# Attention phase: query-max row written straight from the max tile by one DMA, transposing matmul and row copy removed, output accumulators split over two PSUM banks

A Trainium2 kernel in raw Bass, reviewed for correctness before it was run.

## The reference

~~~python
import numpy as np
import jax
import jax.numpy as jnp
def _softmax(x, axis=-1):
    return jax.nn.softmax(x, axis=axis)
def _gelu(x):
    return jax.nn.gelu(x, approximate=True)
def _silu(x):
    return jax.nn.silu(x)
def _sigmoid(x):
    return jax.nn.sigmoid(x)
def _layernorm(x, axis=-1, eps=1e-05):
    m = jnp.mean(x, axis=axis, keepdims=True)
    v = jnp.var(x, axis=axis, keepdims=True)
    return (x - m) / jnp.sqrt(v + eps)
def _scatter_add(tgt, idx, src, axis=0):
    return tgt.at[idx].add(src)
def _segment_sum(src, seg, n):
    return jax.ops.segment_sum(src, seg, n)
kernel_name = 'mk_xattn_ffn_d1_seqx_r4_076a68'
def setup_inputs(seed: int=0):
    np.random.seed(seed)
    _w = jnp.asarray
    def _rec_inputs():
        import jax
        import jax.numpy as jnp
        _rk = jax.random.key(seed)
        x = -0.0005207 + 1.001 * jax.random.normal(jax.random.fold_in(_rk, 1), (4, 512, 1024), jnp.float32)
        _lenS = 512 - jax.random.randint(jax.random.fold_in(_rk, 7), (4,), 0, max(1, 512 // 4) + 1, jnp.int32)
        _lenS2 = 64 - jax.random.randint(jax.random.fold_in(_rk, 8), (4,), 0, max(1, 64 // 4) + 1, jnp.int32)
        _ctx_4096P = jax.random.normal(jax.random.fold_in(_rk, 11), (4, 16, 1024), jnp.float32)
        _ctx_4096c = jax.random.dirichlet(jax.random.fold_in(_rk, 511), 0.3 * jnp.ones((16,), jnp.float32), (4, 64))
        _ctx_4096t = jnp.einsum('bsk,bkd->bsd', _ctx_4096c, _ctx_4096P)
        _ctx_4096t = _ctx_4096t * jax.lax.rsqrt(jnp.mean(jnp.square(_ctx_4096t)) + 1e-12) * 0.953939
        ctx_4096 = -0.00010331 + 0.999899 * (_ctx_4096t + 0.3 * jax.random.normal(jax.random.fold_in(_rk, 611), (4, 64, 1024), jnp.float32))
        return (x, ctx_4096)
    x, ctx_4096 = _rec_inputs()
    def _L0_xattn_setup():
        import jax, jax.numpy as jnp
        import numpy as np
        B, Q, D = (8, 64, 1024)
        CTX = 1024
        H, KV, HD = (16, 4, 96)
        G = H // KV
        key = jax.random.key(seed)
        ks = jax.random.split(key, 6)
        s = 0.02
        return {'latents': jax.random.normal(ks[0], (B, Q, D), jnp.float32), 'context': jax.random.normal(ks[1], (B, CTX, D), jnp.float32), 'Wq': jax.random.normal(ks[2], (H * HD, D), jnp.float32) * s, 'Wk': jax.random.normal(ks[3], (KV * HD, D), jnp.float32) * s, 'Wv': jax.random.normal(ks[4], (KV * HD, D), jnp.float32) * s, 'Wo': jax.random.normal(ks[5], (D, H * HD), jnp.float32) * s}
    _L0_xattn_all = _L0_xattn_setup()
    _L0_xattn_in = {k: v for k, v in _L0_xattn_all.items() if k in ('Wq', 'Wk', 'Wv', 'Wo')}
    del _L0_xattn_all
    def _L0_ffn_setup():
        import jax, jax.numpy as jnp
        import numpy as np
        HID, INT, LAT, NE, K = (1024, 2048, 512, 8, 2)
        LN_EPS = 1e-05
        def _layernorm(x, gamma, beta):
            mu = jnp.mean(x, axis=-1, keepdims=True)
            var = jnp.var(x, axis=-1, keepdims=True)
            return (x - mu) * jax.lax.rsqrt(var + LN_EPS) * gamma + beta
        key = jax.random.key(seed)
        ks = jax.random.split(key, 8)
        s = lambda d: 1.0 / np.sqrt(d)
        return {'hidden_states': jax.random.normal(ks[0], (4, 512, HID), jnp.float32), 'gate_w': jax.random.normal(ks[1], (HID, NE), jnp.float32) * s(HID), 'up_w': jax.random.normal(ks[2], (HID, INT), jnp.float32) * s(HID), 'down_w': jax.random.normal(ks[3], (INT, HID), jnp.float32) * s(INT), 'fc1_w': jax.random.normal(ks[4], (HID, LAT), jnp.float32) * s(HID), 'fc2_w': jax.random.normal(ks[5], (LAT, HID), jnp.float32) * s(LAT), 'expert_w': jax.random.normal(ks[6], (LAT, LAT), jnp.float32), 'ln_gamma': jnp.ones((HID,), jnp.float32), 'ln_beta': jnp.zeros((HID,), jnp.float32)}
    _L0_ffn_all = _L0_ffn_setup()
    _L0_ffn_in = {k: v for k, v in _L0_ffn_all.items() if k in ('gate_w', 'up_w', 'down_w', 'fc1_w', 'fc2_w', 'expert_w', 'ln_gamma', 'ln_beta')}
    del _L0_ffn_all
    return {'x': x, 'ctx_4096': ctx_4096, 'L0_xattn_Wq': _L0_xattn_in['Wq'], 'L0_xattn_Wk': _L0_xattn_in['Wk'], 'L0_xattn_Wv': _L0_xattn_in['Wv'], 'L0_xattn_Wo': _L0_xattn_in['Wo'], 'L0_ffn_gate_w': _L0_ffn_in['gate_w'], 'L0_ffn_up_w': _L0_ffn_in['up_w'], 'L0_ffn_down_w': _L0_ffn_in['down_w'], 'L0_ffn_fc1_w': _L0_ffn_in['fc1_w'], 'L0_ffn_fc2_w': _L0_ffn_in['fc2_w'], 'L0_ffn_expert_w': _L0_ffn_in['expert_w'], 'L0_ffn_ln_gamma': _L0_ffn_in['ln_gamma'], 'L0_ffn_ln_beta': _L0_ffn_in['ln_beta']}
def reference(x, ctx_4096, L0_xattn_Wq, L0_xattn_Wk, L0_xattn_Wv, L0_xattn_Wo, L0_ffn_gate_w, L0_ffn_up_w, L0_ffn_down_w, L0_ffn_fc1_w, L0_ffn_fc2_w, L0_ffn_expert_w, L0_ffn_ln_gamma, L0_ffn_ln_beta):
    import jax
    import jax.numpy as jnp
    def _L0_xattn_ref(latents, context, Wq, Wk, Wv, Wo):
        import jax, jax.numpy as jnp
        import numpy as np
        B, Q, D = (8, 64, 1024)
        CTX = 1024
        H, KV, HD = (16, 4, 96)
        G = H // KV
        b, q_len, _ = latents.shape
        hidden = jnp.concatenate([context, latents], axis=1)
        s_len = hidden.shape[1]
        q = (latents @ Wq.T).reshape(b, q_len, H, HD)
        k = (hidden @ Wk.T).reshape(b, s_len, KV, HD)
        v = (hidden @ Wv.T).reshape(b, s_len, KV, HD)
        q = q.transpose(0, 2, 1, 3).reshape(b, KV, G, q_len, HD)
        k = k.transpose(0, 2, 1, 3)
        v = v.transpose(0, 2, 1, 3)
        scale = 1.0 / jnp.sqrt(jnp.asarray(HD, q.dtype))
        scores = jnp.einsum('bkgqd,bksd->bkgqs', q, k) * scale
        attn = jax.nn.softmax(scores.astype(jnp.float32), axis=-1).astype(q.dtype)
        out = jnp.einsum('bkgqs,bksd->bkgqd', attn, v)
        out = out.reshape(b, H, q_len, HD).transpose(0, 2, 1, 3).reshape(b, q_len, H * HD)
        return out @ Wo.T
    def _L0_ffn_ref(hidden_states, gate_w, up_w, down_w, fc1_w, fc2_w, expert_w, ln_gamma, ln_beta):
        import jax, jax.numpy as jnp
        import numpy as np
        HID, INT, LAT, NE, K = (1024, 2048, 512, 8, 2)
        LN_EPS = 1e-05
        def _layernorm(x, gamma, beta):
            mu = jnp.mean(x, axis=-1, keepdims=True)
            var = jnp.var(x, axis=-1, keepdims=True)
            return (x - mu) * jax.lax.rsqrt(var + LN_EPS) * gamma + beta
        logits = jnp.einsum('bsh,he->bse', hidden_states, gate_w)
        routing_weights, selected_experts = jax.lax.top_k(logits, K)
        h = jax.nn.relu(jnp.einsum('bsh,hi->bsi', hidden_states, up_w)) ** 2
        shared_out = jnp.einsum('bsi,ih->bsh', h, down_w)
        x_latent = jnp.einsum('bsh,hl->bsl', hidden_states, fc1_w)
        expert_out = jnp.einsum('bsl,lm->bsm', x_latent, expert_w)
        moe_out = expert_out * jnp.sum(routing_weights, axis=-1, keepdims=True)
        routed_out = jnp.einsum('bsl,lh->bsh', moe_out, fc2_w)
        return _layernorm(shared_out + routed_out, ln_gamma, ln_beta)
    x = x + _L0_xattn_ref(_layernorm(x, axis=-1), ctx_4096, L0_xattn_Wq, L0_xattn_Wk, L0_xattn_Wv, L0_xattn_Wo)
    x = x + _L0_ffn_ref(_layernorm(x, axis=-1), L0_ffn_gate_w, L0_ffn_up_w, L0_ffn_down_w, L0_ffn_fc1_w, L0_ffn_fc2_w, L0_ffn_expert_w, L0_ffn_ln_gamma, L0_ffn_ln_beta)
    return x
_drawn_inputs = setup_inputs
def setup_inputs(seed=0):
    import zlib
    import numpy as np
    out = dict(_drawn_inputs(seed))
    spreads = {'L0_ffn_ln_gamma': (1.0, 0.2), 'L0_ffn_ln_beta': (0.0, 0.1)}
    factors = {'L0_xattn_Wq': 3.514, 'L0_xattn_Wk': 3.568}
    for name, (base, spread) in spreads.items():
        noise = np.random.default_rng([zlib.crc32(name.encode()), seed]).standard_normal(out[name].shape)
        drawn = base * np.exp(spread * noise) if base else spread * noise
        out[name] = jnp.asarray(drawn.astype(out[name].dtype))
    for name, factor in factors.items():
        out[name] = (out[name] * factor).astype(out[name].dtype)
    return out
~~~

## The kernel before

This version passed the check below.

Parts that the change does not touch are left out, as marked.

~~~python
import concourse.bass as bass
from concourse import mybir
from contextlib import ExitStack
def xattn_ffn_kernel(nc, x, ctx, wqkv, wo, gate_w, up_w, down_w, fc1_w, fc2_w, expert_w, gamma, beta, out):
    f32 = mybir.dt.float32
    f32r = mybir.dt.float32r
    ALU = mybir.AluOpType
    ACT = mybir.ActivationFunctionType
    AX = mybir.AxisListType
    P = 128
    B, S, D = x.shape
    C = ctx.shape[2] // B
    T = S + C
    HD = 96
    E = wo.shape[0]
    H = E // HD
    KVE = (wqkv.shape[0] * P - E) // 2
    KV = KVE // HD
    G = H // KV
    F = up_w.shape[0] * P
    L = fc1_w.shape[0] * P
    NE = gate_w.shape[1]
    EPS = 1e-5
    SCALE = float(HD) ** -0.5
    DK = D // P
    ST = S // P
    NT = T // P + 1
    QC, KC = E // P, KVE // P
    FC, LC = F // P, L // P
    NB = S
    assert D == 1024 and S == 512 and C == 64 and NT == 5 and KC == 3 and QC == 12 and G == 4
    def dram(name, shape):
        return nc.dram_tensor(name, shape, f32, kind="Internal").ap()
# ... lines 34 to 36 left out
    r_d = nc.dram_tensor("recip_scratch", (B * E // HD * S,), f32, kind="Internal").ap()
# ... lines 38 to 44 left out
    with es:
        SLOT = 2 * D
        MM = es.enter_context(nc.sbuf_tensor("operands", [P, 22 * SLOT + 1032], f32r))
        SF = es.enter_context(nc.sbuf_tensor("staging", [P, 6656], f32))
        ident = es.enter_context(nc.sbuf_tensor("ident", [P, P], f32))
        sm = es.enter_context(nc.sbuf_tensor("small", [P, 336], f32))
        PS = es.enter_context(nc.psum_tensor("psum", [P, 8, NB], f32))
        def mmf(a, n, p=P, p0=0):
            return MM[p0:p0 + p, a:a + n]
        def raw(ap):
# ... lines 55 to 62 left out
        GW = mmf(22 * SLOT, DK * 2 * NE).rearrange("p (k e) -> p k e", k=DK)
# ... lines 64 to 73 left out
        def sem(name, credit=0):
            s = es.enter_context(nc.semaphore(name))
# ... lines 76 to 79 left out
        idle = es.enter_context(nc.semaphore("idle"))
        def parts3(e, o, lh, ll, rh, rl, first, last):
            e.matmul(o, lh, rh, start=first, stop=False)
            e.matmul(o, lh, rl, start=False, stop=False)
            return e.matmul(o, ll, rh, start=False, stop=last)
        ph_start = sem("constants_ready")
        LN_CHAIN = 18
        rt_ps, nt_ps = PS[:, 7, 0:ST], PS[:, 7, 8:8 + ST]
        nmean = sm[:, 80:84]
        def norm_z(tag, xn, last_free, first=(6, 7), tiles=False):
# ... lines 90 to 111 left out
            def dve_norm(e, b, by_tile=None):
                n = [0]
                def link(ins, last=True):
                    n[0] += 1
                    ins.then_inc(ch, 1)
# ... lines 117 to 156 left out
            def act_scale(e, t):
                e.wait_ge(*past(ch, LN_CHAIN))
                e.wait_ge(*past(cx, (t + 1) // 2))
                e.activation(xn[:, t, :], xn[:, t, :], ACT.Copy, scale=rstd[:, t:t + 1]).then_inc(zn, 1)
            def act_sqrt(e, b, to=rt):
                e.wait_ge(*past(ch, b * LN_CHAIN + 14))
# ... lines 163 to 170 left out
            def act_hi(e, b, k):
# ... lines 172 to 174 left out
                else:
                    last_free(e, b)
                e.activation(zhi[:, k, :], z_bank(b, k), ACT.Copy).then_inc(zh, 1)
            def dve_lo(e, b, k):
                e.wait_ge(*past(zh, b * DK + k + 1))
# ... lines 180 to 206 left out
        XN = SF[:, 0:ST * D].rearrange("p (t d) -> p t d", t=ST)
        BC = B * C
        STG = 4 * D
        GWO = 22 * SLOT
        NR = 5
# ... lines 212 to 222 left out
        FIRST = [("ctx", 0), (QC, 0), ("ctx", 1), ("ctx", 2), (QC, 1), ("ctx", 3)]
        FIRST += [(c, h) for c in range(QC + 1, QC + KC) for h in range(2)]
        FIRST += [(c, h) for h in range(2) for c in range(QC + KC, QC + 2 * KC)]
        NF = len(FIRST)
        BY_DVE, BY_POOL = [*range(10), 12, 13, 14, 15], [10, 11]
        LATER = [(c, h) for c in range(QC) for h in range(2)]
        Q_ACT = 10
# ... lines 230 to 253 left out
        def raw_high(e, n):
            e.wait_ge(*past(r_ld[ring(n)], 16 * ring_use(n) + 16))
            e.activation(raw_parts(n)[0], raw_half(n), ACT.Copy).then_inc(w_hia, 1)
        def raw_low(e, n, done):
            e.wait_ge(*past(w_hia, n + 1))
# ... lines 259 to 271 left out
        C_K = KC * 3
        C_ST = C_K + 8
# ... lines 274 to 323 left out
        def p0_act(e):
            def staged_hi(n):
                e.wait_ge(*past(c_mm, n + 1))
                e.activation(c_stage[n][0], c_bank(n), ACT.Copy).then_inc(c_sh, 1)
            for n in range(5):
                raw_high(e, n)
# ... lines 330 to 371 left out
        RS = 2
        a_st = [sem(f"a_stored{r}", 32) for r in range(RS)]
        A_GROUPS = [[QC, QC + 1, QC + 2]] + [[3 * g, 3 * g + 1, 3 * g + 2] for g in range(QC // 3)]
        NQK = QC + KC
        A_EV = NQK + ST
        a_load, a_load_tile, a_norm, a_center, a_scale_z, a_sqrt, a_pet, a_hi, a_lo, a_zl, a_fr, a_zt = norm_z(
            "a", XN, lambda e, b: e.wait_ge(*past(a_acc, b * A_EV)), (5, 6, 7), True)
        def a_sp(e):
            more = [[13], [14, 15, 16], [17, 18], [19, 20], [21, 22], [23]]
# ... lines 381 to 444 left out
        def a_hi_out(e, b, n):
# ... lines 446 to 448 left out
            e.wait_ge(*past(a_st[r], b * (32 * a_uses(A_EV)[r]) + 32 * (n // RS)))
            e.activation(stage[r][0][:, 0:w], a_bank(n), ACT.Copy, scale=a_scale(n)).then_inc(a_sh, 1)
        def a_lo_out(e, b, n):
            w = NB if n < NQK else KVE
# ... lines 453 to 485 left out
        def a_dve(e):
# ... lines 487 to 498 left out
            with e.Fori(0, B - 1) as b:
                body(b, False)
            body(B - 1, True)
        def a_stored(e, b, n):
            for r in range(RS):
                e.wait_ge(*past(a_st[r], 32 * (b * a_uses(A_EV)[r] + a_uses(n)[r])))
        NG = B * KV
        NH = NG * G
        KT = NT * P
        VW = P
        QB, KB, PB, VB = 0, 4 * SLOT, Z0, Z0 + 2 * NT * S
        WO0 = 6
        qp = [[mmf(QB + (2 * p + i) * G * S, G * S, HD + 1) for i in range(2)] for p in range(2)]
        kp = [[mmf(KB + (2 * p + i) * KT, KT, HD + 1) for i in range(2)] for p in range(2)]
        vp = [[mmf(VB + (2 * p + i) * NT * VW, NT * VW).rearrange("p (j d) -> p j d", j=NT) for i in range(2)] for p in range(2)]
        pt = [[mmf(PB + (2 * j + i) * S, S) for i in range(2)] for j in range(NT)]
        assert QB + 4 * G * S <= KB and KB + 4 * KT <= WO0 * SLOT and VB + 4 * NT * VW + 2 * P <= 22 * SLOT
        pst = [SF[:, r * S:(r + 1) * S] for r in range(3)]
        ou = [SF[:, (3 + r) * S:(4 + r) * S] for r in range(7)] + [SF[:, 12 * S:13 * S]]
        rb = [raw(mmf(GWO + r * S, S, HD)) for r in range(2)]
        s4 = [sm[:, 296 + ST * r:296 + ST * (r + 1)] for r in range(2)]
        r4 = [sm[:, 304 + ST * r:304 + ST * (r + 1)] for r in range(2)]
        wo_raw = SF[:, 5 * D:6 * D]
        rowst = [mmf(VB + 4 * NT * VW + r * P, P, ST) for r in range(2)]
        nm = [mmf(22 * SLOT + 1024 + ST * r, ST) for r in range(2)]
        TH = T // 2
        su, su_first = (PS[:, k:k + 2, :].rearrange("p b n -> p (b n)")[:, NB - TH:NB + TH] for k in (0, 6))
        s_bank = [PS[:, k, :] for k in (3, 4, 5, 7)]
        b_qk = [[sem(f"b_qk_{n}_loaded{p}") for n in ("hi", "lo")] for p in range(2)]
        b_vl = [sem(f"b_v_loaded{p}") for p in range(2)]
        b_cst = sem("b_constants")
        b_S, b_mx = sem("b_max_scores"), sem("b_max", 1)
        b_rt, b_rw = sem("b_row_transposed", 2), sem("b_row_copied", 1)
        b_row = [sem(f"b_row_placed{r}", 16) for r in range(2)]
        b_st, b_ex = sem("b_scores"), sem("b_exp", 3)
        b_lw, b_ad = sem("b_fifth_tile_low_copied"), sem("b_fifth_tile_added")
        b_hia, b_hid = sem("b_hi_by_act"), sem("b_hi_by_dve")
        b_lod, b_lop = sem("b_lo_by_dve", 2), sem("b_lo_by_pool", 3)
        b_pt = sem("b_pv_tile", NT)
        b_oe, b_rcp, b_om = sem("b_o_left", 1), sem("b_recip"), sem("b_o_scaled", 2)
        b_s4 = [sem(f"b_sums_turned{r}") for r in range(2)]
        b_rs = [sem(f"b_recip_stored{r}") for r in range(2)]
        b_bc = [sem(f"b_recip_spread{r}") for r in range(2)]
        b_os = [sem(f"b_o_stored{r}", 16) for r in range(2 * G)]
        wo_ld, wo_hi, wo_lo = sem("wo_loaded"), sem("wo_hi"), sem("wo_lo", 1)
        NI = NG // 2
        NWO = QC // 2
        def head(i, o):
            return i * (2 * G) + o
        def nth(i, o, d):
            return i * (2 * G // d) + o // d
        def sum_row(i, o):
            return r_d[bass.ds(head(i, o) * S, S)]
        def before(i, o, k):
            return (i, o - k) if o >= k else (i - 1, o - k + 2 * G)
        def place(o):
            return (o // G) % 2, o % G
        def b_load_q(e, g, p, i):
            e.dma_start(raw(qp[p][i][0:HD, :]).rearrange("p (h s) -> p h s", h=G),
                        q_d[i][bass.ds(g * (G * HD), G * HD), :].rearrange("(h p) s -> p h s", p=HD)).then_inc(b_qk[p][i], 16)
        def b_load_k(e, g, p, i):
# ... lines 560 to 563 left out
                e.dma_start(raw(vp[p][i][:, 0:ST, 0:HD]),
                            v_d[i][bass.ds(g * T, S), :].rearrange("(j p) d -> p j d", p=P)).then_inc(b_vl[p], 16)
        def b_load_vc(e, g, p):
            for i, to in ((0, vp[p][0][0:C]), (0, vp[p][0][C:P]), (1, vp[p][1][0:C])):
                e.dma_start(raw(to[:, ST, 0:HD]), v_d[i][bass.ds(g * T + S, C), :]).then_inc(b_vl[p], 16)
        def b_sp_eng(e):
            def row_in(i, o):
                p, a = place(o)
                r = o % 2
                e.wait_ge(*past(b_rw, head(i, o) + 1))
                e.sem_inc(idle, 1)
                e.dma_start(raw(qp[p][0][HD:HD + 1, a * S:(a + 1) * S]).rearrange("o (u s) -> o u s", u=ST),
                            raw(rowst[r])).then_inc(b_row[r], 16)
            def turn(i, o):
                r = o % 2
                e.wait_ge(*past(b_oe, head(i, o) + 1))
                e.sem_inc(idle, 1)
                e.dma_start(s4[r], ou[o][HD:HD + 1, :].rearrange("o (p c) -> o p c", c=ST)).then_inc(b_s4[r], 16)
            def put_recip(i, o):
                r = o % 2
                e.wait_ge(*past(b_rcp, head(i, o) + 1))
                e.sem_inc(idle, 1)
                e.dma_start(sum_row(i, o).rearrange("(p c) -> p c", c=ST), r4[r]).then_inc(b_rs[r], 16)
            def spread(i, o):
                r = o % 2
                e.wait_ge(*past(b_rs[r], 16 * nth(i, o, 2) + 16))
                e.sem_inc(idle, 1)
                e.wait_ge(*past(b_om, head(i, o) - 1))
                e.sem_inc(idle, 1)
                e.dma_start(rb[r], sum_row(i, o).partition_broadcast(HD)).then_inc(b_bc[r], 16)
            def store(i, o):
                e.wait_ge(*past(b_om, head(i, o) + 1))
                e.sem_inc(idle, 1)
                e.dma_start(o_d[bass.ds(head(i, o) * HD, HD), :], ou[o][0:HD, :]).then_inc(b_os[o], 16)
            def body(i, last, first=False):
                for hh in range(2 * G):
# ... lines 600 to 619 left out
                    if a == 2 and not (last and p == 1):
                        e.wait_ge(*past(b_pt, g * (G * NT)))
                        e.sem_inc(idle, 1)
                        b_load_vc(e, g + 1, 1 - p)
# ... lines 624 to 661 left out
            store(NI - 1, 2 * G - 1)
        def fill(e, k, ap, value):
            if k:
                e.wait_ge(*past(b_cst, k))
            e.memset(raw(ap), value).then_inc(b_cst, 1)
        def b_pool(e):
            def lo(i, o, j):
                k = {0: 1, 2: 2, 4: 3}[j]
                e.wait_ge(*past(b_hia, head(i, o) * 3 + k))
                if j < ST:
                    e.tensor_tensor(pt[j][1], pst[j // 2], raw(pt[j][0]), ALU.subtract).then_inc(b_lop, 1)
                else:
                    e.tensor_tensor(pt[j][0][C:P], pst[j // 2][0:C], raw(pt[j][0][0:C]), ALU.subtract).then_inc(b_lop, 1)
            def scale(i, o):
                r = o % 2
                e.wait_ge(*past(b_bc[r], 16 * nth(i, o, 2) + 16))
                e.wait_ge(*past(b_oe, head(i, o) + 1))
                e.tensor_tensor(ou[o][0:HD, :], ou[o][0:HD, :], rb[r], ALU.mult).then_inc(b_om, 1)
            def wo_low(i, q, h):
                e.wait_ge(*past(wo_hi, i * 4 + q * 2 + h + 1))
                e.tensor_tensor(wo_part(i, q, D + h * NB), wo_raw[:, h * NB:(h + 1) * NB], raw(wo_part(i, q, h * NB)),
                                ALU.subtract).then_inc(wo_lo, 1)
            def body(i, last, with_wo, first=False):
                for hh in range(2 * G):
# ... lines 686 to 689 left out
                    else:
                        e.wait_ge(*past(b_om, head(i, hh) - 4))
                    lo(i, hh, 4)
                    e.wait_ge(*past(b_lop, head(i, hh) * 3 + 3))
                    if not (last and hh + 1 >= 2 * G):
                        lo(i, hh + 1, 0)
# ... lines 696 to 712 left out
            for p in range(2):
                fill(e, 10 + p * 6, vp[p][0][:, 0:ST, HD:VW], 1.0)
                fill(e, 11 + p * 6, vp[p][0][0:C, ST, HD:VW], 1.0)
                fill(e, 12 + p * 6, vp[p][0][C:P, ST, HD:VW], 1.0)
                fill(e, 13 + p * 6, vp[p][1][:, 0:ST, HD:VW], 0.0)
                fill(e, 14 + p * 6, vp[p][1][0:C, ST, HD:VW], 0.0)
                fill(e, 15 + p * 6, vp[p][1][C:P, ST, :], 0.0)
            e.wait_ge(*past(b_cst, N_CST))
            lo(0, 0, 0)
            lo(0, 0, 2)
            body(0, False, True, True)
            with e.Fori(1, NWO) as i:
                body(i, False, True)
            with e.Fori(NWO, NI - 1) as i:
                body(i, False, False)
            body(NI - 1, True, False)
            for o in range(2 * G - 4, 2 * G - 1):
                scale(NI - 1, o)
            c_units_lo(e, 1, (0, 1))
            scale(NI - 1, 2 * G - 1)
        N_CST = 22
        def wo_part(i, q, off):
            if isinstance(i, int):
                return mmf((WO0 + 2 * i + q) * SLOT + off, NB)
            return MM[:, bass.ds(i * (2 * SLOT) + ((WO0 + q) * SLOT + off), NB)]
        def b_pe_max(e, i, o, u, bank=su):
            p, a = place(o)
            if a == 0 and u == 0:
                e.wait_ge(*past(b_qk[p][0], 32 * nth(i, o, 2 * G) + 32))
            e.wait_ge(*past(b_mx, head(i, o) * ST + u))
            for h in range(2):
                m = e.matmul(bank[:, h * TH:(h + 1) * TH], qp[p][0][0:HD, a * S + u * P:a * S + (u + 1) * P],
                             kp[p][0][0:HD, h * TH:(h + 1) * TH], start=True, stop=True)
            m.then_inc(b_S, 1)
        def b_pe_row(e, i, o):
            e.wait_ge(*past(b_mx, head(i, o) * ST + ST))
            e.wait_ge(*past(b_rw, head(i, o)))
            e.matmul(PS[0:ST, 2, 0:P], nm[o % 2], ident[:].bitcast(f32r), start=True, stop=True).then_inc(b_rt, 1)
        def b_pe_first(e, t, k):
            if t and k % 2:
                b_pe_max(e, 0, t - 1, k // 2, su_first)
            if t > 1 and k == ST:
                b_pe_row(e, 0, t - 2)
        def b_pe(e):
            def st(i, o, j):
                p, a = place(o)
                if j == 0:
                    e.wait_ge(*past(b_row[o % 2], 16 * nth(i, o, 2) + 16))
                    if a == 0:
                        e.wait_ge(*past(b_qk[p][1], 32 * nth(i, o, 2 * G) + 32))
                m = head(i, o)
                if j == 0 or j == 2:
                    e.wait_ge(*past(b_lod, m * 2 + j // 2 - 1))
                else:
                    e.wait_ge(*past(b_ex, m * NT + {1: -2, 3: 0, 4: 1}[j]))
                kh, kl = (t[:, j * P:(j + 1) * P] for t in kp[p])
                qh, ql = (t[:, a * S:(a + 1) * S] for t in qp[p])
                bank = s_bank[(o * NT + j) % 4]
                if j < ST:
                    parts3(e, bank, kh, kl, qh, ql, True, True).then_inc(b_st, 1)
                else:
                    e.matmul(bank, kh, qh, start=True, stop=False)
                    e.matmul(bank, kl, ql, start=False, stop=True).then_inc(b_st, 1)
            def pv(i, o, j):
                p, a = place(o)
                if j == 0:
                    e.wait_ge(*past(b_oe, head(i, o)))
                    if a == 0:
                        e.wait_ge(*past(b_vl[p], 80 * nth(i, o, 2 * G) + 80))
                if j % 2:
                    e.wait_ge(*past(b_lod, head(i, o) * 2 + (j + 1) // 2))
                else:
                    e.wait_ge(*past(b_lop, head(i, o) * 3 + j // 2 + 1))
                v0, v1 = (t[:, j, :] for t in vp[p])
                if j < ST:
                    parts3(e, PS[:, 6, :], v0, v1, pt[j][0], pt[j][1], j == 0, False).then_inc(b_pt, 1)
                else:
                    e.matmul(PS[:, 6, :], v0, pt[j][0], start=False, stop=False)
                    e.matmul(PS[:, 6, :], v1, pt[j][0], start=False, stop=True).then_inc(b_pt, 1)
            def body(i, last):
                for hh in range(2 * G):
                    for j in range(NT):
                        if not (last and hh + 1 >= 2 * G):
                            st(i, hh + 1, j)
                        if not (last and hh + 3 >= 2 * G):
                            if j < ST:
                                b_pe_max(e, i, hh + 3, j)
                            else:
                                b_pe_row(e, i, hh + 3)
                        if last and hh == 2 * G - 1 and j == 0:
                            e.wait_ge(*past(b_mx, NH * ST))
                            e.wait_ge(*past(wo_lo, 2 * QC))
                            c_step(e, 0, 0, 0)
                        pv(i, hh, j)
            e.wait_ge(*past(a_ev, B * A_EV - 2))
            e.wait_ge(*past(b_cst, 10))
            b_pe_row(e, 0, 2)
            for j in range(NT):
                st(0, 0, j)
            e.wait_ge(*past(a_ev, B * A_EV))
            e.wait_ge(*past(b_cst, N_CST))
            with e.Fori(0, NI - 1) as i:
                body(i, False)
            body(NI - 1, True)
        def b_act(e):
            def exp(i, o, j):
                m = head(i, o)
                if j < ST:
                    e.wait_ge(*past(b_st, m * NT + j + 1))
                else:
                    e.wait_ge(*past(b_ad, m + 1))
                bank = s_bank[(o * NT + j) % 4]
                if j % 2:
                    e.activation(bank, bank, ACT.Exp).then_inc(b_ex, 1)
                else:
                    e.wait_ge(*past(b_lop, m * 3 + j // 2 - 2))
                    n = P if j < ST else C
                    e.activation(pst[j // 2][0:n], bank[0:n], ACT.Exp).then_inc(b_ex, 1)
            def hi(i, o, j):
                t = head(i, o) * NT + j
                e.wait_ge(*past(b_ex, t + 1))
                e.wait_ge(*past(b_pt, t + 1 - NT))
                n = P if j < ST else C
                e.activation(pt[j][0][0:n], pst[j // 2][0:n], ACT.Copy).then_inc(b_hia, 1)
            def lower(i, o):
                m = head(i, o)
                e.wait_ge(*past(b_st, m * NT + NT))
                e.wait_ge(*past(b_lop, m * 3))
                e.activation(pst[2][0:C], s_bank[(o * NT + ST) % 4][C:P], ACT.Copy).then_inc(b_lw, 1)
            def tiles(i, o, loads=None):
                hi(i, o, 0)
                exp(i, o, 2)
                if loads:
                    loads()
                exp(i, o, 3)
                hi(i, o, 2)
                lower(i, o)
            def out(i, o):
                e.wait_ge(*past(b_pt, head(i, o) * NT + NT))
                e.wait_ge(*past(b_os[o], 16 * nth(i, o, 2 * G)))
                e.activation(ou[o], PS[:, 6, :], ACT.Copy).then_inc(b_oe, 1)
            def load_wo(i, q):
                c = i * 2 + q
                e.wait_ge(*past(wo_lo, c * 2))
                e.dma_start(wo_raw, wo[bass.ds(c * P, P), :]).then_inc(wo_ld, 16)
            def wo_high(i, q, h):
                e.wait_ge(*past(wo_ld, (i * 2 + q) * 16 + 16))
                e.activation(wo_part(i, q, h * NB), wo_raw[:, h * NB:(h + 1) * NB], ACT.Copy).then_inc(wo_hi, 1)
            def body(i, last, with_wo, first=False):
                for hh in range(2 * G):
# ... lines 863 to 868 left out
                    def loads():
                        if a == 0 and not (first and p == 0) and not (last and p == 1):
                            b_load_q(e, g + 1, 1 - p, 1)
                        if a == 1 and not (last and p == 1):
                            e.wait_ge(*past(b_pt, g * (G * NT)))
                            b_load_v(e, g + 1, 1 - p)
                        if with_wo and a == 1:
# ... lines 876 to 893 left out
            a_stored(e, B, 0)
            body(0, False, True, True)
            with e.Fori(1, NWO) as i:
                body(i, False, True)
            with e.Fori(NWO, NI - 1) as i:
                body(i, False, False)
            body(NI - 1, True, False)
        def b_dve_max(e, i, o, u, bank=su):
            if u == 0:
                e.wait_ge(*past(b_rt, head(i, o) - 1))
            e.wait_ge(*past(b_S, head(i, o) * ST + u + 1))
            e.tensor_reduce(nm[o % 2][:, u:u + 1], bank[:, 0:T], AX.X, ALU.max, negate=True).then_inc(b_mx, 1)
        def b_dve_row(e, i, o):
            e.wait_ge(*past(b_rt, head(i, o) + 1))
            e.wait_ge(*past(b_row[o % 2], 16 * nth(i, o, 2)))
            e.tensor_copy(rowst[o % 2], PS[0:ST, 2, 0:P]).then_inc(b_rw, 1)
        def b_dve_first(e, t):
            for u in range(ST if t else 0):
                if t > 1 and u == 2:
                    b_dve_row(e, 0, t - 2)
                b_dve_max(e, 0, t - 1, u, su_first)
        def b_dve(e):
            def split(i, o, j):
                t = head(i, o) * NT + j
                k = head(i, o) * 2 + (j + 1) // 2
                e.wait_ge(*past(b_ex, t + 1))
                e.wait_ge(*past(b_pt, t + 1 - NT))
                bank = s_bank[(o * NT + j) % 4]
                e.tensor_copy(pt[j][0], bank).then_inc(b_hid, 1)
                e.wait_ge(*past(b_hid, k))
                e.tensor_tensor(pt[j][1], bank, raw(pt[j][0]), ALU.subtract).then_inc(b_lod, 1)
            def add(i, o):
                bank = s_bank[(o * NT + ST) % 4]
                e.wait_ge(*past(b_lw, head(i, o) + 1))
                e.tensor_tensor(bank[0:C], bank[0:C], pst[2][0:C], ALU.add).then_inc(b_ad, 1)
            def recip(i, o):
                r = o % 2
                e.wait_ge(*past(b_s4[r], 16 * nth(i, o, 2) + 16))
                e.reciprocal(r4[r], s4[r]).then_inc(b_rcp, 1)
            def body(i, last, first=False):
                for hh in range(2 * G):
                    to_max = not (last and hh + 3 >= 2 * G)
                    to_split = not (last and hh + 1 >= 2 * G)
                    if to_max:
                        b_dve_max(e, i, hh + 3, 0)
                        b_dve_max(e, i, hh + 3, 1)
                    if to_split:
                        split(i, hh + 1, 1)
                    if to_max:
                        b_dve_max(e, i, hh + 3, 2)
                        b_dve_max(e, i, hh + 3, 3)
                    if not (first and hh < 2):
                        recip(*before(i, hh, 2))
                    if to_split:
                        split(i, hh + 1, 3)
                    if to_max:
                        b_dve_row(e, i, hh + 3)
                    if to_split:
                        add(i, hh + 1)
            e.wait_ge(*past(a_acc, B * A_EV))
            split(0, 0, 1)
            split(0, 0, 3)
            b_dve_row(e, 0, 2)
            add(0, 0)
            body(0, False, True)
            with e.Fori(1, NI - 1) as i:
                body(i, False)
            body(NI - 1, True)
            recip(NI - 1, 2 * G - 2)
            recip(NI - 1, 2 * G - 1)
        halves = [SF[:, h * NB:(h + 1) * NB] for h in range(2)]
        j_ld = [sem(f"job_raw{h}") for h in range(2)]
# ... lines 966 to 986 left out
        def job_hi(e, j, m, free=None):
            if free:
                free()
            for h in range(2):
                e.wait_ge(*past(j_ld[h], m * 16 + 16))
                e.activation(job_part(j, h, slot_hi), halves[h], ACT.Copy).then_inc(j_hi, 1)
        def job_lo(e, j, m, done):
            for h in range(2):
# ... lines 995 to 998 left out
        D_GROUPS = [[("u", 0), ("u", 1), ("u", 2)], [("u", 3), ("u", 4), ("u", 5)], [("f", 0), ("u", 6), ("u", 7)],
                    [("f", 1), ("u", 8), ("u", 9)], [("f", 2), ("u", 10), ("u", 11)], [("u", 12), ("u", 13)],
                    [("f", 3), ("u", 14), ("u", 15)]]
        JOBS_C = {0: [("u", 0)], 1: [("u", 1), ("u", 2)], 2: [("u", 3)]}
        JOBS_FIRST = {-1: [("u", 4), ("u", 5)] + D_GROUPS[2], 0: D_GROUPS[3], 1: [("u", 10), ("u", 11)], 2: [("f", 2), ("u", 12), ("u", 13)],
                      3: D_GROUPS[6], 6: [("f", 0)]}
        JOBS_MID = {-1: [("f", 1)], 2: [("f", 2)], 3: [("f", 3)], 4: [("f", 0)]}
        JOBS_LAST = {-1: [("f", 1)], 0: [("e", 0), ("e", 1), ("e", 2)], 1: [("e", 3), ("e", 4), ("e", 5)],
                     2: [("f", 2), ("e", 6), ("e", 7)], 3: [("f", 3), ("e", 8), ("e", 9)], 4: [("e", 10), ("e", 11)],
                     5: [("e", 12), ("e", 13)]}
        JOBS_E = [("e", c) for c in (FC, 14, 15, *range(FC + 1, FC + LC))]
        E_ORDER = list(range(14)) + [c for _, c in JOBS_E]
        def flat(jobs):
            return [(at, j) for at in sorted(jobs) for j in jobs[at]]
        N_C = len(flat(JOBS_C))
        N_FIRST = len(flat(JOBS_FIRST))
        N_MID = len(flat(JOBS_MID))
        N_LAST = len(flat(JOBS_LAST))
        M_FIRST = N_C
        M_MID = M_FIRST + N_FIRST
        M_LAST = M_MID + N_MID * (B - 2)
        M_E = M_LAST + N_LAST
        d_up, d_fc, e_sl = sem("d_up_slots"), sem("d_fc_slots"), sem("e_slots")
        DONE = {"u": d_up, "f": d_fc, "e": e_sl}
        CU = QC // 4
        CUB = 0
        cu = [[mmf(CUB + (2 * u + i) * CU * P, CU * P).rearrange("p (c s) -> p c s", c=CU) for i in range(2)] for u in range(4)]
        assert CUB + 8 * CU * P <= 2 * SLOT
        XR = SF[:, 5 * D:6 * D]
# ... lines 1028 to 1036 left out
        NQ = 4
        FQ = D // NQ
        FB = 1
# ... lines 1040 to 1072 left out
        def f_expert_hi(e):
            e.wait_ge(*past(f_xld, 16))
            e.activation(exT[0], ex_raw, ACT.Copy).then_inc(f_xhi, 1)
        def f_fc2_hi(e, i):
            e.wait_ge(*past(f_ld[i % 2], 16 * (i // 2) + 16))
            if i > 1:
                e.wait_ge(*past(f_mm, i - 1))
            e.activation(f2[i % 2][0], f2_raw[i % 2], ACT.Copy).then_inc(f_hi, 1)
        def f_evac(e, i):
            e.wait_ge(*past(f_mm, i + 1))
            e.wait_ge(*past(f_st, i * 16))
            e.activation(f_out, f_bank(i), ACT.Copy).then_inc(f_ev, 1)
        def f_expert_lo(e):
            e.wait_ge(*past(f_xhi, 1))
# ... lines 1087 to 1096 left out
        def c_first_loads(e):
            e.wait_ge(*past(b_st, (NH - G) * NT))
            e.sem_inc(idle, 1)
            for r in range(2 * G):
# ... lines 1101 to 1144 left out
        def c_units_hi(e, n, units=range(4)):
            for u in units:
                e.wait_ge(*past(cc_ld[u], n * 16 + 16))
                e.activation(cu[u][0], raw(cu[u][1]), ACT.Copy).then_inc(cc_hi, 1)
        def c_units_lo(e, n, units=range(4)):
            for u in units:
# ... lines 1151 to 1199 left out
        def c_step(e, n, t, k):
# ... lines 1201 to 1204 left out
            for h in range(2):
                hs = slice(h * NB, (h + 1) * NB)
                m = parts3(e, PS[:, c_bank0(n) + h, :], cu[u][0][:, c, :], cu[u][1][:, c, :],
                           wh[:, hs], wl[:, hs], k == 0, k == QC - 1)
            if c == CU - 1:
                m.then_inc(cc_use, 1)
        def c_pe(e):
            at = {0: [0, 1], 4: [2], 5: [3], 8: [4], 9: [5], 11: [6]}
            def tile(b, t, transposes=False):
                e.wait_ge(*past(cc_x1, b * ST + t - 1))
                for k in range(0 if b or t else 1, QC):
                    if transposes:
                        for q in at.get(k, []):
                            d_pet0(e, 0, q)
                    c_step(e, b * ST + t, t, k)
            for b in range(B - 1):
                for t in range(ST):
                    tile(b, t)
                    if b == FB:
                        f_product(e, t)
# ... lines 1225 to 1227 left out
        def c_dve(e):
            def tile(b, t):
                n = b * ST + t
                e.wait_ge(*past(cc_use, n * 4 + 4))
                e.wait_ge(*past(cc_xl, n * 16 + 16))
                e.tensor_tensor(XR, PS[:, c_bank0(n):c_bank0(n) + 2, :].rearrange("p b n -> p (b n)"), XR, ALU.add).then_inc(cc_x1, 1)
            for b in range(B - 1):
                for t in range(ST):
# ... lines 1236 to 1249 left out
        D_ALL = [c for g in D_GROUPS for c in g]
        D_CUM = [sum(len(x) for x in D_GROUPS[:g + 1]) for g in range(len(D_GROUPS))]
        ND = len(D_ALL)
# ... lines 1253 to 1255 left out
        D_USES = [sum(len(x) > c for x in D_GROUPS) for c in range(3)]
# ... lines 1257 to 1261 left out
        GC = 7
# ... lines 1263 to 1286 left out
        def d_pe(e):
# ... lines 1288 to 1291 left out
            def body(b, last):
# ... lines 1293 to 1304 left out
                def gate(g):
# ... lines 1306 to 1311 left out
                    if g == 1:
                        e.wait_ge(*past(d_gl, b + 1))
                        e.sem_inc(idle, 1)
                        e.transpose(PS[:, 6, 0:P], gTs, ident[:]).then_inc(d_gt, 1)
                mm_groups(e, b, D_GROUPS, d_zl, wait_bank, job_slot, d_acc, slot_ready, gate, d_fr, None if last else pet)
            e.wait_ge(*past(cc_x1, B * ST - 1))
# ... lines 1318 to 1320 left out
        def d_act(e):
            def body(b, last):
# ... lines 1323 to 1339 left out
                for g, chunks in enumerate(D_GROUPS):
# ... lines 1341 to 1346 left out
                    for c, ch in enumerate(chunks):
                        e.wait_ge(*past(d_acc, b * ND + n + c + 1))
                        e.wait_ge(*past(d_st[c], b * (16 * D_USES[c]) + 16 * sum(len(x) > c for x in D_GROUPS[:g])))
                        e.activation(st2[c], PS[:, 3 * (g % 2) + c, :], ACT.Relu if ch[0] == "u" else ACT.Copy).then_inc(d_ev, 1)
                    if g == len(D_GROUPS) - 1 and not last:
                        d_hi(e, b + 1, DK - 1)
# ... lines 1353 to 1418 left out
        NK = FC + LC
        EU = NK // 4
# ... lines 1421 to 1431 left out
        E_CHAIN = 12
# ... lines 1433 to 1453 left out
        def e_job_hi(e, k):
            for h in range(2):
                q = 2 * k + h
                e.wait_ge(*past(e_jl[q % 6], 16 * (q // 6) + 16))
                e.activation(job_part(JOBS_E[k], h, slot_hi), e_raw[q % 6], ACT.Copy).then_inc(j_hi, 1)
        def e_job_lo(e, k):
            j, m = JOBS_E[k], M_E + k
# ... lines 1461 to 1503 left out
        def e_unit_hi(e, n, u):
            e.wait_ge(*past(e_ld[u], n * 16 + 16))
            e.activation(eu[u][0], raw(eu[u][1]), ACT.Copy).then_inc(e_hi, 1)
        def e_pool(e):
            def split(n, u):
# ... lines 1509 to 1565 left out
        def e_act(e):
            def step(b, t, first=0):
# ... lines 1568 to 1571 left out
                e.wait_ge(*past(e_st[r], b * (16 * ST // 2) + 16 * (t // 2)))
                e.activation(yb[r], bank2(e_bank(t, FC, 0)), ACT.Copy, scale=rw[:, bass.ds(n, 1)]).then_inc(e_y, 1)
                e_unit_hi(e, n + 1, 3)
                e.wait_ge(*past(e_ch, n * E_CHAIN + 7))
# ... lines 1576 to 1599 left out
            e.wait_ge(*past(e_st[r], (B - 1) * (16 * ST // 2) + 16 * (ST // 2 - 1)))
            e.activation(yb[r], bank2(e_bank(ST - 1, FC, 0)), ACT.Copy, scale=rw[:, n:n + 1]).then_inc(e_y, 1)
            e.wait_ge(*past(e_ch, n * E_CHAIN + 7))
            e.activation(rt[:, 0:1], rec[:, 0:1], ACT.Sqrt).then_inc(e_sq, 1)
# ... lines 1604 to 1609 left out
        def e_dve(e):
            def tile(b, t, final=False):
                n, r = b * ST + t, t % 2
                q = [0]
                def link(ins, last=True):
                    q[0] += 1
                    ins.then_inc(e_ch, 1)
# ... lines 1617 to 1626 left out
                if final:
                    for h in range(2):
                        e.wait_ge(*past(e_half, h + 2))
                        e.tensor_tensor(half(h), PS[:, e_bank(t, 0, h), :], half(h), ALU.add).then_inc(e_add, 1)
                        e.wait_ge(*past(e_add, n + h + 1))
                        stat(h)
# ... lines 1633 to 1670 left out
            d_sp_eng(e)
            e_sp_eng(e)
        @block.gpsimd
        def _(e):
            for s, credit in credits.values():
                if credit:
                    e.sem_inc(s, credit)
            e.memset(ident[:], 0.0).then_inc(ph_start, 1)
            e.wait_ge(*past(ph_start, 1))
            e.affine_select(out=ident[:].bitcast(f32r), in_=ident[:], compare_op=ALU.not_equal, fill=1.0, base=0,
                                pattern=[[-1, P]], channel_multiplier=1).then_inc(ph_start, 1)
            p0_pool(e)
            b_pool(e)
            c_pool(e)
            d_pool(e)
            e_pool(e)
        @block.scalar
        def _(e):
            p0_act(e)
# ... lines 1690 to 1710 left out
_P = "L0_xattn_"
_F = "L0_ffn_"
def kernel(**inputs):
# ... lines 1714 to 1740 left out
    aps = [nc.dram_tensor(k, v.shape, mybir.dt.from_np(v.dtype), kind="ExternalInput").ap() for k, v in arrays.items()]
    out = nc.dram_tensor("out", arrays["in_x"].shape, mybir.dt.float32, kind="ExternalOutput").ap()
# ... lines 1743 to 1746 left out
~~~

## The change

The negated row maxima used to reach the extra contraction row of `qp` through a PE transpose into PSUM bank 2, a VectorE copy and a DMA. The new version takes the queries of each max tile at a stride of four, so `nm[p, u]` belongs to query 4p+u and one DMA lays the whole tile out as a contiguous row. This removes a matmul and a copy per head, two semaphores and the staging buffers. Bank 2, now free, holds the output accumulator of even heads, so that PE need not wait for the previous head's evacuation.

~~~diff
--- before.py
+++ after.py
@@ -518,25 +518,23 @@
         rb = [raw(mmf(GWO + r * S, S, HD)) for r in range(2)]
         s4 = [sm[:, 296 + ST * r:296 + ST * (r + 1)] for r in range(2)]
         r4 = [sm[:, 304 + ST * r:304 + ST * (r + 1)] for r in range(2)]
         wo_raw = SF[:, 5 * D:6 * D]
-        rowst = [mmf(VB + 4 * NT * VW + r * P, P, ST) for r in range(2)]
         nm = [mmf(22 * SLOT + 1024 + ST * r, ST) for r in range(2)]
         TH = T // 2
         su, su_first = (PS[:, k:k + 2, :].rearrange("p b n -> p (b n)")[:, NB - TH:NB + TH] for k in (0, 6))
         s_bank = [PS[:, k, :] for k in (3, 4, 5, 7)]
         b_qk = [[sem(f"b_qk_{n}_loaded{p}") for n in ("hi", "lo")] for p in range(2)]
         b_vl = [sem(f"b_v_loaded{p}") for p in range(2)]
         b_cst = sem("b_constants")
         b_S, b_mx = sem("b_max_scores"), sem("b_max", 1)
-        b_rt, b_rw = sem("b_row_transposed", 2), sem("b_row_copied", 1)
         b_row = [sem(f"b_row_placed{r}", 16) for r in range(2)]
         b_st, b_ex = sem("b_scores"), sem("b_exp", 3)
         b_lw, b_ad = sem("b_fifth_tile_low_copied"), sem("b_fifth_tile_added")
         b_hia, b_hid = sem("b_hi_by_act"), sem("b_hi_by_dve")
         b_lod, b_lop = sem("b_lo_by_dve", 2), sem("b_lo_by_pool", 3)
         b_pt = sem("b_pv_tile", NT)
-        b_oe, b_rcp, b_om = sem("b_o_left", 1), sem("b_recip"), sem("b_o_scaled", 2)
+        b_oe, b_rcp, b_om = sem("b_o_left", 2), sem("b_recip"), sem("b_o_scaled", 2)
         b_s4 = [sem(f"b_sums_turned{r}") for r in range(2)]
         b_rs = [sem(f"b_recip_stored{r}") for r in range(2)]
         b_bc = [sem(f"b_recip_spread{r}") for r in range(2)]
         b_os = [sem(f"b_o_stored{r}", 16) for r in range(2 * G)]
@@ -546,8 +544,10 @@
         def head(i, o):
             return i * (2 * G) + o
         def nth(i, o, d):
             return i * (2 * G // d) + o // d
+        def o_bank(o):
+            return PS[:, 6 if o % 2 else 2, :]
         def sum_row(i, o):
             return r_d[bass.ds(head(i, o) * S, S)]
         def before(i, o, k):
             return (i, o - k) if o >= k else (i - 1, o - k + 2 * G)
@@ -569,12 +569,12 @@
         def b_sp_eng(e):
             def row_in(i, o):
                 p, a = place(o)
                 r = o % 2
-                e.wait_ge(*past(b_rw, head(i, o) + 1))
+                e.wait_ge(*past(b_mx, head(i, o) * ST + ST))
                 e.sem_inc(idle, 1)
-                e.dma_start(raw(qp[p][0][HD:HD + 1, a * S:(a + 1) * S]).rearrange("o (u s) -> o u s", u=ST),
-                            raw(rowst[r])).then_inc(b_row[r], 16)
+                e.dma_start(raw(qp[p][0][HD:HD + 1, a * S:(a + 1) * S]).rearrange("o (p u) -> o p u", u=ST),
+                            raw(nm[r])).then_inc(b_row[r], 16)
             def turn(i, o):
                 r = o % 2
                 e.wait_ge(*past(b_oe, head(i, o) + 1))
                 e.sem_inc(idle, 1)
@@ -740,20 +740,14 @@
             if a == 0 and u == 0:
                 e.wait_ge(*past(b_qk[p][0], 32 * nth(i, o, 2 * G) + 32))
             e.wait_ge(*past(b_mx, head(i, o) * ST + u))
             for h in range(2):
-                m = e.matmul(bank[:, h * TH:(h + 1) * TH], qp[p][0][0:HD, a * S + u * P:a * S + (u + 1) * P],
+                m = e.matmul(bank[:, h * TH:(h + 1) * TH], qp[p][0][0:HD, a * S:(a + 1) * S].rearrange("d (p u) -> d p u", u=ST)[:, :, u],
                              kp[p][0][0:HD, h * TH:(h + 1) * TH], start=True, stop=True)
             m.then_inc(b_S, 1)
-        def b_pe_row(e, i, o):
-            e.wait_ge(*past(b_mx, head(i, o) * ST + ST))
-            e.wait_ge(*past(b_rw, head(i, o)))
-            e.matmul(PS[0:ST, 2, 0:P], nm[o % 2], ident[:].bitcast(f32r), start=True, stop=True).then_inc(b_rt, 1)
         def b_pe_first(e, t, k):
             if t and k % 2:
                 b_pe_max(e, 0, t - 1, k // 2, su_first)
-            if t > 1 and k == ST:
-                b_pe_row(e, 0, t - 2)
         def b_pe(e):
             def st(i, o, j):
                 p, a = place(o)
                 if j == 0:
@@ -775,39 +769,35 @@
                     e.matmul(bank, kl, ql, start=False, stop=True).then_inc(b_st, 1)
             def pv(i, o, j):
                 p, a = place(o)
                 if j == 0:
-                    e.wait_ge(*past(b_oe, head(i, o)))
+                    e.wait_ge(*past(b_oe, head(i, o) - 1))
                     if a == 0:
                         e.wait_ge(*past(b_vl[p], 80 * nth(i, o, 2 * G) + 80))
                 if j % 2:
                     e.wait_ge(*past(b_lod, head(i, o) * 2 + (j + 1) // 2))
                 else:
                     e.wait_ge(*past(b_lop, head(i, o) * 3 + j // 2 + 1))
                 v0, v1 = (t[:, j, :] for t in vp[p])
                 if j < ST:
-                    parts3(e, PS[:, 6, :], v0, v1, pt[j][0], pt[j][1], j == 0, False).then_inc(b_pt, 1)
+                    parts3(e, o_bank(o), v0, v1, pt[j][0], pt[j][1], j == 0, False).then_inc(b_pt, 1)
                 else:
-                    e.matmul(PS[:, 6, :], v0, pt[j][0], start=False, stop=False)
-                    e.matmul(PS[:, 6, :], v1, pt[j][0], start=False, stop=True).then_inc(b_pt, 1)
+                    e.matmul(o_bank(o), v0, pt[j][0], start=False, stop=False)
+                    e.matmul(o_bank(o), v1, pt[j][0], start=False, stop=True).then_inc(b_pt, 1)
             def body(i, last):
                 for hh in range(2 * G):
                     for j in range(NT):
                         if not (last and hh + 1 >= 2 * G):
                             st(i, hh + 1, j)
-                        if not (last and hh + 3 >= 2 * G):
-                            if j < ST:
-                                b_pe_max(e, i, hh + 3, j)
-                            else:
-                                b_pe_row(e, i, hh + 3)
+                        if j < ST and not (last and hh + 3 >= 2 * G):
+                            b_pe_max(e, i, hh + 3, j)
                         if last and hh == 2 * G - 1 and j == 0:
                             e.wait_ge(*past(b_mx, NH * ST))
                             e.wait_ge(*past(wo_lo, 2 * QC))
                             c_step(e, 0, 0, 0)
                         pv(i, hh, j)
             e.wait_ge(*past(a_ev, B * A_EV - 2))
             e.wait_ge(*past(b_cst, 10))
-            b_pe_row(e, 0, 2)
             for j in range(NT):
                 st(0, 0, j)
             e.wait_ge(*past(a_ev, B * A_EV))
             e.wait_ge(*past(b_cst, N_CST))
@@ -849,9 +839,9 @@
                 lower(i, o)
             def out(i, o):
                 e.wait_ge(*past(b_pt, head(i, o) * NT + NT))
                 e.wait_ge(*past(b_os[o], 16 * nth(i, o, 2 * G)))
-                e.activation(ou[o], PS[:, 6, :], ACT.Copy).then_inc(b_oe, 1)
+                e.activation(ou[o], o_bank(o), ACT.Copy).then_inc(b_oe, 1)
             def load_wo(i, q):
                 c = i * 2 + q
                 e.wait_ge(*past(wo_lo, c * 2))
                 e.dma_start(wo_raw, wo[bass.ds(c * P, P), :]).then_inc(wo_ld, 16)
@@ -899,19 +889,13 @@
                 body(i, False, False)
             body(NI - 1, True, False)
         def b_dve_max(e, i, o, u, bank=su):
             if u == 0:
-                e.wait_ge(*past(b_rt, head(i, o) - 1))
+                e.wait_ge(*past(b_row[o % 2], 16 * nth(i, o, 2)))
             e.wait_ge(*past(b_S, head(i, o) * ST + u + 1))
             e.tensor_reduce(nm[o % 2][:, u:u + 1], bank[:, 0:T], AX.X, ALU.max, negate=True).then_inc(b_mx, 1)
-        def b_dve_row(e, i, o):
-            e.wait_ge(*past(b_rt, head(i, o) + 1))
-            e.wait_ge(*past(b_row[o % 2], 16 * nth(i, o, 2)))
-            e.tensor_copy(rowst[o % 2], PS[0:ST, 2, 0:P]).then_inc(b_rw, 1)
         def b_dve_first(e, t):
             for u in range(ST if t else 0):
-                if t > 1 and u == 2:
-                    b_dve_row(e, 0, t - 2)
                 b_dve_max(e, 0, t - 1, u, su_first)
         def b_dve(e):
             def split(i, o, j):
                 t = head(i, o) * NT + j
@@ -945,16 +929,13 @@
                     if not (first and hh < 2):
                         recip(*before(i, hh, 2))
                     if to_split:
                         split(i, hh + 1, 3)
-                    if to_max:
-                        b_dve_row(e, i, hh + 3)
                     if to_split:
                         add(i, hh + 1)
             e.wait_ge(*past(a_acc, B * A_EV))
             split(0, 0, 1)
             split(0, 0, 3)
-            b_dve_row(e, 0, 2)
             add(0, 0)
             body(0, False, True)
             with e.Fori(1, NI - 1) as i:
                 body(i, False)
@@ -1211,8 +1192,10 @@
         def c_pe(e):
             at = {0: [0, 1], 4: [2], 5: [3], 8: [4], 9: [5], 11: [6]}
             def tile(b, t, transposes=False):
                 e.wait_ge(*past(cc_x1, b * ST + t - 1))
+                if b * ST + t == 1:
+                    e.wait_ge(*past(b_oe, NH))
                 for k in range(0 if b or t else 1, QC):
                     if transposes:
                         for q in at.get(k, []):
                             d_pet0(e, 0, q)
@@ -1676,9 +1659,9 @@
                 if credit:
                     e.sem_inc(s, credit)
             e.memset(ident[:], 0.0).then_inc(ph_start, 1)
             e.wait_ge(*past(ph_start, 1))
-            e.affine_select(out=ident[:].bitcast(f32r), in_=ident[:], compare_op=ALU.not_equal, fill=1.0, base=0,
+            e.affine_select(out=ident[:], in_=ident[:], compare_op=ALU.not_equal, fill=1.0, base=0,
                                 pattern=[[-1, P]], channel_multiplier=1).then_inc(ph_start, 1)
             p0_pool(e)
             b_pool(e)
             c_pool(e)
~~~

## The check

The check is the build for the chip, then a run in the instruction-level simulator with its race detector on. The run must end, and the outputs must be finite and agree with the reference within bounds. The ways it can end:

A. it passes
B. a data race: two accesses to the same memory (SBUF, PSUM or DRAM) that nothing orders, a PSUM bank conflict among them
C. a semaphore race: a wait that different increments can meet, or an increment or clear that is not ordered with a wait and can change what the wait sees
D. deadlock or hang: instructions wait on each other for ever, whether the build finds the cycle, the simulator stops, or the run times out
E. NaN or inf turns up in an output or on the way
F. wrong values: finite, but they differ from the reference by more than the check allows
G. a read of memory that was never written or still holds another tile's data, or an access out of bounds
H. the build refuses the kernel: no space, an operand or instruction that the hardware rules do not allow, or a check of the builder such as low-precision accumulation
I. the chip stops the program with an error

## The review, before the run

**Index mapping: safe.** The stationary slice `rearrange("d (p u) -> d p u", u=ST)[:, :, u]` puts query 4p+u on PSUM partition p. The reduce writes `nm[p, u]`, and `"o (p u) -> o p u"` lands it at 4p+u. `turn` already uses the inverse shape.

**`nm` reuse: safe.** VectorE rewrites `nm[o % 2]` only after `past(b_row[o % 2], 16 * nth(i, o, 2))`. With credit 16, head 2 needs 32, which means row 0 has landed. The DMA waits for `head*ST+ST` maxima. Two row DMAs of one parity are never in flight together.

**Output banks: safe in steady state.** Banks are su 0/1, scores 3/4/5/7, outputs 2/6. `pv` of head m waits for `b_oe` at m-1, plus credit 2. That is m+1, so `out` of head m-2 is done; heads 0 and 1 pass on the credit. `out` reads the same `o_bank(o)`. At the end, `c_pe` adds `past(b_oe, NH)` before tile 1, which covers bank 2 if that tile uses it.

**Steady-state progress: safe.** The max of head hh+3 now waits for row hh+1. PE already waits for that row in `st(i, hh + 1, 0)` before issuing the max matmul, so no new cycle appears.

**`ident`: safe on the visible code.** The f32r matmul with it is gone; the transpose shown takes it as f32. A hidden f32r use would be a build matter.

**Entry to the phase: least trust.** Heads 0 to 2 compute their maxima during the last V tiles into `su_first`. That is flat columns 224 to 799 of banks 6 and 7, so it includes bank 7 columns 0 to 287.

The old `b_pe` issued `b_pe_row(e, 0, 2)` before the first `st`. That call waited for `past(b_mx, 12)`, so every `su_first` reduce had finished reading. The call is deleted and nothing replaces its wait.

PE's last `b_mx` wait is now in `b_pe_max(0, 2, 3)`, at count 11 plus credit. It covers the eleven earlier reduces but not the twelfth, which reads the result of that very matmul.

PE then runs `st(0, 0, j)`. For j=3 the bank is `s_bank[3]`, which is bank 7, written over all 512 columns. Its waits are:
- `b_ex` at 0 with credit 3, already met.
- From j=0, `b_row[0]` at 16 plus credit. This is head 0's row, which VectorE itself now awaits before head 2's first max, so it cannot follow the twelfth reduce.
- `b_lod` on credit alone, and the load semaphore `b_qk[0][1]`. The loads are of group 0, from batch 0, and need nothing of the last max.
- `a_ev` at `B * A_EV - 2`, which leaves the last two V tiles out, while head 2's maxima run inside the last one.
- `b_cst` at 10, early constant fills.

The next `b_mx` wait that covers the twelfth reduce is `b_pe_max(0, 3, 0)` inside `body`, after all five `st(0, 0, j)`. So a PE write to bank 7 and a VectorE `tensor_reduce` read of bank 7 have no ordering. The Trainium skill's PSUM page says a TensorE write against a VectorE access in the same bank and quadrant is a collision that hardware does not arbitrate. Nine matmuls come first, so timing may hide it, but a race detector looks for ordering.

**Second doubt: the same entry on SP.** Head 2's first max now waits, inside `a_dve`, for `row_in(0, 0)`, which lives in `b_sp_eng`. If `a_sp` must first store the last V tile, that store needs VectorE's later low part, and the wait is a cycle. The split `a_ev` and `b_cst` waits suggest row 0 was meant to arrive early, but the SP order is not shown.

**Numerics:** the same maxima are subtracted; nothing new.

Chances: A 14%, B 52%, C 3%, D 24%, E 1%, F 2%, G 1%, H 2%, I 1%.

Forecast: B

## The result

The version failed with a data race.

~~~text
PsumBankConflict: PSUM bank conflict (core 0): DVE READ(psum) and the earlier PE WRITE(psum) both use PSUM bank 7, partitions 0-31, and nothing orders them: the earlier instruction is PE instruction #2108 and engine DVE is only synchronized with PE instructions through #2096. Two engines may not access one 2048-byte PSUM bank within the same 32-partition quadrant at the same time, reads included and whether or not their bytes overlap (here partitions 0-127 on PE and 0-127 on DVE): the bank is one single-ported RAM per partition and the hardware does not arbitrate. On trn2 the NEFF runs to completion and NRT reports TRAINIUM_NC_ERROR_TYPE_PSUM_COLLISION (NRT_EXEC_COMPLETED_WITH_ERR, code 1004), a colliding read can return corrupted data and a colliding Activation or DVE write is mostly dropped; measured for every pairing of a PE write, an Activation read or write and a DVE read or write in one block, clean across quadrants and across banks. Order the two with a semaphore wait, or put them on different banks. (neuron-cc's scheduler fences such pairs, in a pass concourse does not run; Tile serializes the accesses to each PSUM bank.)
Prior Instruction I-9986 :  PE Matmult out=[dt.float32@psum_set+3584:[[4096, 128], [1, 512]]] in=[dt.float32r@operands_set:[[46088, 97], [1, 512]], dt.float32r@operands_set+9216:[[46088, 97], [1, 128]]] start_tensor_calc=False stop_tensor_calc=True tile_size=(128, 128) tile_position=(0, 0)  update:S[b_scores]++1
Current Instruction I-6950 : DVE TensorReduce wait:S[b_max_scores]>=12 out=[dt.float32r@operands_set+46083:[[46088, 128], [1, 1]]] in=[dt.float32@psum_set+3296:[[4096, 128], [1, 576]]] op=AluOpType.max axis=AxisListType.X negate=True  update:S[b_max]++1
~~~

## The repair

A later version passed the same check. Against the failing version:

~~~diff
--- before.py
+++ after.py
@@ -792,18 +792,20 @@
                             b_pe_max(e, i, hh + 3, j)
                         if last and hh == 2 * G - 1 and j == 0:
                             e.wait_ge(*past(b_mx, NH * ST))
                             e.wait_ge(*past(wo_lo, 2 * QC))
                             c_step(e, 0, 0, 0)
                         pv(i, hh, j)
             e.wait_ge(*past(a_ev, B * A_EV - 2))
             e.wait_ge(*past(b_cst, 10))
             for j in range(NT):
+                if j == 3:
+                    e.wait_ge(*past(b_mx, 3 * ST))
                 st(0, 0, j)
             e.wait_ge(*past(a_ev, B * A_EV))
             e.wait_ge(*past(b_cst, N_CST))
             with e.Fori(0, NI - 1) as i:
                 body(i, False)
             body(NI - 1, True)
         def b_act(e):
             def exp(i, o, j):
                 m = head(i, o)
~~~

## Why

**The fault.** Heads 0 to 2 take their maxima in `su_first`. Its slice `[:, NB - TH:NB + TH]` starts at bank 6, with NB = 512 and TH = 288, so it covers flat columns 224 to 799. The last 288 of these are columns 0 to 287 of bank 7. Bank 7 is also `s_bank[3]`, the score bank of `st(0, 0, 3)`, because (0 * 5 + 3) % 4 = 3.

Before the change, `b_pe` called `b_pe_row(e, 0, 2)` ahead of the first `st`. Its line `e.wait_ge(*past(b_mx, head(i, o) * ST + ST))` came to count 12, so PE could not start the scores until all twelve early reduces had finished. The change deleted the call because the transpose was no longer needed, and the wait went with it.

**What was left.** PE's last `b_mx` wait before the scores is in `b_pe_max` for head 2, u = 3, at 2 * 4 + 3 = 11. That covers eleven reduces. The twelfth reads the product of that same matmul. The waits inside `st(0, 0, 0)` to `st(0, 0, 3)` are on row 0, on the `b_qk` loads, and on `b_lod` and `b_ex` counts met by credit, if `past` adds the credit, as its use suggests. Head 0's row precedes even the first max of head 2. None of these orders the twelfth reduce.

**The message.**
- The DVE read starts at 3296 = 6 * 512 + 224 and has 576 columns, which is `su_first`. Its output 46083 is `nm[0]` (22 * 2048 + 1024 = 46080) plus u = 3. Its wait is `b_max_scores` >= 12. This is the reduce of head 2, u = 3.
- The PE write starts at 3584 = 7 * 512. Its stationary operand at 9216 is the low part of `kp[0]` (8192 + 640) plus 3 * 128. Its moving operand at 0 is the query high part for a = 0. With start false and stop true, it is the third matmul of `st(0, 0, 3)`. The same operands recur at o = 8 inside `body`, but by then `b_pe_max` for head 3 has waited for count 12.
- PE #2108 less #2096 is 12, which fits four score tiles of three matmuls after the matmul that raised `b_max_scores` to 12. That fit assumes waits are not numbered.

The simulator recorded the PE write before the reduce's read, so in this run the nine matmuls of the first three tiles did not keep the write behind the read.

**The repair.** The whole of it is `if j == 3:` and `e.wait_ge(*past(b_mx, 3 * ST))`. The count is 12, and each reduce increments `b_mx` itself, so the scores of tile 3 go into bank 7 only after the twelfth read has completed. This is a true ordering and not a way round the checker. Tiles 0 to 2 need no such wait, since they use banks 3, 4 and 5, and tile 4 uses bank 3 again. Bank 6, the other half of `su_first`, is first written within `b_pe` by `pv` of head 1. That comes after `b_pe_max(e, 0, 3, 0)`, which already waits for 12. No other line differs.

The repaired version adds only a wait and passes. The strided queries, the direct row DMA, the two output banks and the SP order at entry therefore stand as they are; an added wait could not have removed a deadlock.

**Not settled.** What values the failing version would have produced is not run. The reduce could have taken a wrong maximum. A finite wrong shift is mostly cancelled by the softmax sum, and how large the output error would have been is not known.

## On a chip

Yes, it could do harm. By the Trainium skill's PSUM page, a TensorE write and a VectorE read in one bank and quadrant at the same time are not arbitrated: the run ends with status 1004 and the read can return wrong data. By the code, a score write that lands before the reduce also replaces the values it should have read, even if the two never meet in one cycle.

## The review in hindsight

The review forecast B and named the very score tile and reduce that the message reports. The deciding step was to ask what else the deleted call had done: "The call is deleted and nothing replaces its wait." It then counted PE's last remaining wait, "at count 11 plus credit", and saw that the twelfth reduce lies outside it. Last, it went through each wait in `st(0, 0, j)` for j = 3 to show that none stands in.

Its reservation "Nine matmuls come first, so timing may hide it" did not matter to the check, since, as the same sentence goes on, "a race detector looks for ordering". The 24% for a deadlock rested on the SP order at entry, which is left out above. The repaired version passed with that order unchanged, so no such cycle exists.

## What to carry to other kernels

When an instruction is deleted because its result is no longer needed, list the waits it carried and find, for each, the later instructions on that engine that relied on it. A wait written for one buffer may also be the only order protecting another, here a PSUM bank used for a different purpose in the previous phase. At a phase boundary, check each bank's last reader against its first new writer by semaphore count. A gap of several instructions is not an order.
